# A change to a kernel

A Trainium2 kernel in raw Bass. Each change is traced through the code before it is run; then its result is given, and at the end why.

## The inputs

From the reference program:

~~~python
kernel_name = 'mk_xattn_ffn_d1_seqx_r2_3bedf5'
~~~

The reference program's inputs, by name, type and shape:

~~~text
x: float32 [4, 2048, 512]
ctx_1024: float32 [4, 154, 512]
L0_xattn_Wq: float32 [512, 1024]
L0_xattn_Wkv: float32 [512, 2048]
L0_xattn_Wout: float32 [1024, 512]
L0_xattn_bout: float32 [512]
L0_ffn_w1: float32 [2048, 512]
L0_ffn_b1: float32 [2048]
L0_ffn_w2: float32 [512, 2048]
L0_ffn_b2: float32 [512]
L0_ffn_gamma: float32 [512]
L0_ffn_beta: float32 [512]
~~~

## The kernel

This version passes the check below.

~~~python
import concourse.bass as bass
from concourse import mybir
from contextlib import ExitStack
FP32 = mybir.dt.float32
BF16 = mybir.dt.bfloat16
I16 = mybir.dt.int16
ALU = mybir.AluOpType
ACT = mybir.ActivationFunctionType
AX = mybir.AxisListType
P = 128
B, S, D = 4, 2048, 512
HID = 2048
KV = 154
INNER = 1024
T = B * S // P
KD, KH, KI = D // P, HID // P, INNER // P
HALF = HID // 2
BODY = 8
TURNS = T // BODY
TAIL = KV - P
NB = B * (TAIL + 1)
WELEMS = HID * D
EPS = 1e-5
QMAX = 127.0
OFFSET = 2 ** 14
ROUND = 1.5 * 2 ** 23
MAGIC = ROUND + OFFSET
def block_program(nc, x, ctxT, wvT, wout, bout, w1T, b1, w2T, b2, gamma, beta, out, tail_rows):
    es = ExitStack()
    with es:
        def sb(name, shape, dt=FP32):
            return es.enter_context(nc.sbuf_tensor(name, shape, dt))
        def ps(name, shape, dt=FP32):
            return es.enter_context(nc.psum_tensor(name, shape, dt))
        def sem(name):
            return es.enter_context(nc.semaphore(name))
        w1q = sb("w1q", [P, KD, HID], BF16)
        w2q = sb("w2q", [P, KH, D], BF16)
        gamma_b = sb("gamma_b", [P, D])
        beta_b = sb("beta_b", [P, D])
        b2_b = sb("b2_b", [P, D])
        bout_b = sb("bout_b", [P, D])
        b1_b = sb("b1_b", [P, HID])
        attn = sb("attn", [P, 4 * B, D])
        ident = sb("ident", [P, P], BF16)
        x1 = sb("x1", [P, 8, D])
        xb = sb("xb", [P, 8, D])
        hx = sb("hx", [P, 4, D])
        xqT = sb("xqT", [P, 2, KD, P], BF16)
        hid = sb("hid", [P, 2, HID])
        hround = sb("hround", [P, 2, HID])
        hqT = sb("hqT", [P, 2, KH, P], BF16)
        y = sb("y", [P, 4, D])
        stat6 = sb("stat6", [P, 8, 6])
        mv = sb("mv", [P, 8, 2])
        var_e = sb("var_e", [P, 8])
        rstd = sb("rstd", [P, 8])
        xmax = sb("xmax", [P, 8])
        xstep = sb("xstep", [P, 8])
        xscale = sb("xscale", [P, 8])
        xdeq = sb("xdeq", [P, 8])
        hmax = sb("hmax", [P, 8])
        hstep = sb("hstep", [P, 8])
        hscale = sb("hscale", [P, 8])
        hdeq = sb("hdeq", [P, 8])
        neg_half = sb("neg_half", [P, 1])
        flat = xb[:, 2:8, :].rearrange("p r n -> p (r n)")
        ctx = flat[:, 0:KD * B * KV].rearrange("p (k n) -> p k n", k=KD)
        ctx_tail = flat[:, KD * B * KV:KD * (B * KV + NB)]\
            .rearrange("p (k n) -> p k n", k=KD)
        raw = sb("raw", [P, 2 * KI, D])
        wv_raw, wout_raw = raw[:, 0:KI, :], raw[:, KI:2 * KI, :]
        w2_raw = raw[:, :, :].rearrange("p k n -> p (k n)")
        w1_raw = [hid, hround]
        wvo = hqT[:, :, :, :].rearrange("p a k n -> p (a k n)").bitcast(FP32)\
            .rearrange("p (k n) -> p k n", k=KD)
        tail_out = y[0:NB, 0, :]
        pick_mean = y[0:NB, 1, 0:P]
        wpart = sb("wpart", [P, 2, 16])
        wsum = sb("wsum", [P, 2])
        wmean = sb("wmean", [P, 2])
        wscale = sb("wscale", [P, 2])
        ones = sb("ones", [P, P])
        p_ffn1 = ps("p_ffn1", [P, HID])
        p_hT = ps("p_hT", [P, KH, P], BF16)
        p_xT = ps("p_xT", [P, KD, 2 * P], BF16)
        p_y = ps("p_y", [P, D])
        p_mean = p_xT[:, :, :].rearrange("p k n -> p (k n)").bitcast(FP32)
        p_wsum = p_hT[:, :, :].rearrange("p k n -> p (k n)").bitcast(FP32)
        ins_loaded = [sem(f"ins_loaded{i}") for i in range(KI)]
        ctx_loaded = sem("ctx_loaded")
        w1_loaded = [sem(f"w1_loaded{k}") for k in range(2)]
        w2_loaded = [sem(f"w2_loaded{k}") for k in range(4)]
        vec_loaded = sem("vec_loaded")
        b1_loaded = sem("b1_loaded")
        ones_set, ident_set = sem("ones_set"), sem("ident_set")
        wvo_done, wvo_copied = sem("wvo_done"), sem("wvo_copied")
        ctx_means, tail_gathered = sem("ctx_means"), sem("tail_gathered")
        attn_done, attn_copied = sem("attn_done"), sem("attn_copied")
        mean_done, mean_copied = sem("mean_done"), sem("mean_copied")
        pick_set = sem("pick_set")
        tail_stored = sem("tail_stored")
        attn_spread = [sem(f"attn_spread{b}") for b in range(B)]
        wparts_done = [sem(f"wparts_done{j}") for j in range(2)]
        wsum_done = [sem(f"wsum_done{j}") for j in range(2)]
        wtotal_done = [sem(f"wtotal_done{j}") for j in range(2)]
        wmean_done = [sem(f"wmean_done{j}") for j in range(2)]
        wscale_done = [sem(f"wscale_done{j}") for j in range(2)]
        wround_done = [sem(f"wround_done{j}") for j in range(2)]
        wclip_done = [sem(f"wclip_done{j}") for j in range(2)]
        wround_dve = [sem(f"wround_dve{j}") for j in range(2)]
        wclip_dve = [sem(f"wclip_dve{j}") for j in range(2)]
        wq_ready = [sem(f"wq_ready{j}") for j in range(2)]
        x_loaded = [sem(f"x_loaded{r}") for r in range(8)]
        x1_ready, xb_ready = sem("x1_ready"), sem("xb_ready")
        bn_done, stats_ready = sem("bn_done"), sem("stats_ready")
        var_e_done, rstd_ready = sem("var_e_done"), sem("rstd_ready")
        xstd_done, xgamma_done, xnormed = sem("xstd_done"), sem("xgamma_done"), sem("xnormed")
        xmax_done, xstep_done, xscale_ready = sem("xmax_done"), sem("xstep_done"), sem("xscale_ready")
        xdeq_ready, xround_done = sem("xdeq_ready"), sem("xround_done")
        xT_done, xqT_ready = sem("xT_done"), sem("xqT_ready")
        ffn1_done, bias_done, gelu_done = sem("ffn1_done"), sem("bias_done"), sem("gelu_done")
        hmax_done, hstep_done, hscale_ready = sem("hmax_done"), sem("hstep_done"), sem("hscale_ready")
        hdeq_ready, hround_done = sem("hdeq_ready"), sem("hround_done")
        hT_done, hqT_ready = sem("hT_done"), sem("hqT_ready")
        ffn2_done, y_ready = sem("ffn2_done"), sem("y_ready")
        y_stored = [sem(f"y_stored{r}") for r in range(4)]
        def col(t, c):
            return t[:, c % 8:c % 8 + 1]
        def live(i, c, ahead):
            return not isinstance(i, int) or 0 <= BODY * i + c + ahead < T
        def run(eng, step, before=None):
            for c in range(BODY):
                if before and c in before:
                    before[c]()
                step(0, c)
            with eng.Fori(1, TURNS - 1) as i:
                for c in range(BODY):
                    step(i, c)
            for c in range(BODY):
                step(TURNS - 1, c)
            for c in range(3):
                step(TURNS, c)
        def w_piece(j, n):
            return w1_raw[n // 2][:, n % 2, :] if j == 0 else w2_raw[:, n * HID:(n + 1) * HID]
        def wq_piece(j, n):
            return w1q[:, n, :] if j == 0 else w2q[:, 4 * n:4 * n + 4, :].rearrange("p k n -> p (k n)")
        block = es.enter_context(nc.Block())
        @block.sync
        def _(sp):
            def load_x(t):
                sp.dma_start(x1[:, t, :], x[t * P:(t + 1) * P, :]).then_inc(x_loaded[t], 16)
            for k in range(KI):
                sp.dma_start(wv_raw[:, k, :], wvT[k * P:(k + 1) * P, :]).then_inc(ins_loaded[k], 16)
            sp.dma_start(bout_b[:, :], bout.partition_broadcast(P)).then_inc(vec_loaded, 16)
            for k in range(2):
                for h in range(2):
                    sp.dma_start(w1_raw[k][:, h, :], w1T[(2 * k + h) * P:(2 * k + h + 1) * P, :])\
                        .then_inc(w1_loaded[k], 16)
            for v, t in ((gamma_b, gamma), (beta_b, beta), (b2_b, b2)):
                sp.dma_start(v[:, :], t.partition_broadcast(P)).then_inc(vec_loaded, 16)
            for t in range(6):
                load_x(t)
            def load_w2(k):
                sp.dma_start(raw[:, 4 * k:4 * k + 4, :],
                             w2T[k * 4 * P:(k + 1) * 4 * P, :].rearrange("(k p) n -> p k n", p=P))\
                    .then_inc(w2_loaded[k], 16)
            def spread_tail(b):
                mean = tail_rows[B * TAIL + b, :]
                sp.dma_start(attn[0:TAIL, 4 * b + 1, :], tail_rows[b * TAIL:(b + 1) * TAIL, :])\
                    .then_inc(attn_spread[b], 16)
                sp.dma_start(attn[TAIL:P, 4 * b + 1, :], mean.partition_broadcast(P - TAIL))\
                    .then_inc(attn_spread[b], 16)
                for r in ((2, 3) if b else (3,)):
                    sp.dma_start(attn[:, 4 * b + r, :], mean.partition_broadcast(P))\
                        .then_inc(attn_spread[b], 16)
            sp.wait_ge(wvo_done, 4)
            load_w2(0)
            load_w2(1)
            sp.wait_ge(attn_copied, 1)
            sp.dma_start(tail_rows, tail_out).then_inc(tail_stored, 16)
            load_w2(2)
            sp.wait_ge(tail_stored, 16)
            spread_tail(0)
            load_w2(3)
            load_x(6)
            load_x(7)
            sp.dma_start(b1_b[:, :], b1.partition_broadcast(P)).then_inc(b1_loaded, 16)
            for b in range(1, B):
                spread_tail(b)
            def step(i, c):
                s = BODY * i + c
                if live(i, c, 8):
                    sp.wait_ge(xb_ready, s + 1)
                    sp.dma_start(x1[:, c, :], x[bass.ds((s + 8) * P, P), :]).then_inc(x_loaded[c], 16)
                if live(i, c, -3):
                    sp.wait_ge(y_ready, s - 2)
                    sp.dma_start(out[bass.ds((s - 3) * P, P), :], y[:, (c - 3) % 4, :])\
                        .then_inc(y_stored[(c - 3) % 4], 16)
            run(sp, step)
            for r in range(4):
                sp.wait_ge(y_stored[r], 16 * (T // 4))
        @block.gpsimd
        def _(pool):
            pool.memset(ones[:, :], 1.0).then_inc(ones_set, 1)
            pool.memset(neg_half[:, :], -0.5).then_inc(ones_set, 1)
            pool.memset(ident[:, :], 0.0).then_inc(ident_set, 1)
            pool.wait_ge(ident_set, 1)
            pool.affine_select(out=ident[:, :], in_=ident[:, :], compare_op=ALU.not_equal, fill=1.0,
                               base=0, pattern=[[-1, P]], channel_multiplier=1).then_inc(ident_set, 1)
            pool.memset(pick_mean, 0.0).then_inc(pick_set, 1)
            pool.wait_ge(pick_set, 1)
            pool.affine_select(out=pick_mean, in_=pick_mean, compare_op=ALU.not_equal, fill=1.0,
                               base=-(B * TAIL), pattern=[[0, P]], channel_multiplier=1).then_inc(pick_set, 1)
            def add_attention(i, c):
                tok, r = (i, c + 2) if c + 2 < BODY else (i + 1, c + 2 - BODY)
                if isinstance(tok, int):
                    tok = tok % TURNS
                at = 2 * tok + r if r < 2 else 4 * (tok // 2) + 2
                if isinstance(tok, int):
                    a = attn[:, at, :]
                else:
                    a = attn[:, bass.ds(at, 1), :].rearrange("p a n -> p (a n)")
                pool.tensor_tensor(x1[:, c, :], x1[:, c, :], a, ALU.add).then_inc(x1_ready, 1)
            def factor(t, c):
                pool.tensor_scalar(col(var_e, c), mv[:, c % 8, 1:2], 1.0 + EPS, EPS * EPS,
                                   ALU.mult, ALU.add).then_inc(var_e_done, 1)
                pool.wait_ge(var_e_done, t + 1)
                pool.tensor_tensor(col(rstd, c), col(var_e, c), neg_half[:, :], ALU.pow)\
                    .then_inc(rstd_ready, 1)
            def affine(t, c):
                h = hx[:, c % 4, :]
                pool.wait_ge(xstd_done, t + 1)
                pool.tensor_tensor(h, h, gamma_b[:, :], ALU.mult).then_inc(xgamma_done, 1)
                pool.wait_ge(xgamma_done, t + 1)
                pool.tensor_tensor(h, h, beta_b[:, :], ALU.add).then_inc(xnormed, 1)
            def round_h(t, c):
                pool.wait_ge(xscale_ready, t + 1)
                pool.tensor_tensor(col(xdeq, c), col(xstep, c), wmean[:, 0:1], ALU.mult)\
                    .then_inc(xdeq_ready, 1)
                h = hx[:, c % 4, :]
                pool.tensor_scalar(h, h, col(xscale, c), MAGIC, ALU.mult, ALU.add)\
                    .then_inc(xround_done, 1)
            def add_b2(t, c, slot_used):
                pool.wait_ge(xstd_done, t + 1)
                if slot_used:
                    pool.wait_ge(y_ready, t - 7)
                pool.tensor_tensor(xb[:, c % 8, :], x1[:, c % 8, :], b2_b[:, :], ALU.add)\
                    .then_inc(xb_ready, 1)
            def first_sum(t):
                pool.wait_ge(x_loaded[t], 16)
                add_attention(0, t)
            def first_factor(t):
                pool.wait_ge(stats_ready, t + 1)
                factor(t, t)
            pool.wait_ge(ones_set, 2)
            pool.wait_ge(mean_copied, 1)
            first_sum(0)
            first_sum(1)
            first_factor(0)
            pool.wait_ge(vec_loaded, 64)
            affine(0, 0)
            first_factor(1)
            pool.wait_ge(wmean_done[0], 1)
            round_h(0, 0)
            affine(1, 1)
            first_sum(2)
            round_h(1, 1)
            first_sum(3)
            first_factor(2)
            affine(2, 2)
            first_sum(4)
            first_factor(3)
            add_b2(0, 0, False)
            first_sum(5)
            add_b2(1, 1, False)
            def step(i, c):
                s = BODY * i + c
                if live(i, c, 1) and live(i, c, -1):
                    round_h(s + 1, c + 1)
                n, r = i + (c + 6) // BODY, (c + 6) % BODY
                if live(i, c, -2):
                    pool.wait_ge(hstep_done, s - 1)
                    if not live(i, c, -3):
                        pool.wait_ge(wmean_done[1], 1)
                if live(i, c, 6):
                    pool.wait_ge(x_loaded[r], 16 * (n + 1))
                if live(i, c, 4):
                    pool.wait_ge(stats_ready, s + 5)
                if live(i, c, -2):
                    pool.tensor_tensor(col(hdeq, c - 2), col(hstep, c - 2), wmean[:, 1:2], ALU.mult)\
                        .then_inc(hdeq_ready, 1)
                if live(i, c, 6):
                    add_attention(n, r)
                if live(i, c, 4):
                    factor(s + 4, c + 4)
                if live(i, c, 2):
                    add_b2(s + 2, c + 2, live(i, c, -6))
                if live(i, c, 3):
                    affine(s + 3, c + 3)
            def rest_of_attention():
                pool.wait_ge(attn_copied, 1 + B)
                for b in range(B):
                    pool.wait_ge(attn_spread[b], 64 if b else 48)
            before = {0: lambda: pool.wait_ge(attn_copied, 1 + B),
                      1: rest_of_attention}
            run(pool, step, before)
        @block.scalar
        def _(act):
            for k in range(KI):
                act.dma_start(wout_raw[:, k, :], wout[k * P:(k + 1) * P, :]).then_inc(ins_loaded[k], 16)
            act.dma_start(ctx[:, :, :], ctxT.rearrange("(k p) n -> p k n", p=P)).then_inc(ctx_loaded, 16)
            for m in range(KD):
                act.wait_ge(wvo_done, m + 1)
                nc.scalar.activation(wvo[:, m, :], p_ffn1[:, m * D:(m + 1) * D], ACT.Copy)\
                    .then_inc(wvo_copied, 1)
            def round_weights(j):
                act.wait_ge(wscale_done[j], 1)
                for n in range(2):
                    w = w_piece(j, n)
                    nc.scalar.activation(w, w, ACT.Copy, scale=wscale[:, j:j + 1], bias=ROUND)\
                        .then_inc(wround_done[j], 1)
            def put_out(j, n):
                act.wait_ge(wclip_done[j], n + 1)
                nc.scalar.activation(wq_piece(j, n), w_piece(j, n), ACT.Copy, bias=-ROUND)\
                    .then_inc(wq_ready[j], 1)
            def evac_x(t, c):
                act.wait_ge(xT_done, t + 1)
                nc.scalar.activation(xqT[:, c % 2, :, :], p_xT[:, :, 0:P].bitcast(I16),
                                     ACT.Copy, bias=-float(OFFSET)).then_inc(xqT_ready, 1)
            round_weights(0)
            put_out(0, 0)
            act.wait_ge(mean_done, 1)
            nc.scalar.activation(attn[:, 2, :], p_mean, ACT.Copy).then_inc(mean_copied, 1)
            put_out(0, 1)
            for n in range(8):
                if n % 2 == 0:
                    act.wait_ge(w2_loaded[n // 2], 16)
                if n >= 1:
                    act.wait_ge(wparts_done[1], n)
                nc.scalar.activation(y[:, 2:4, :], raw[:, 2 * n:2 * n + 2, :], ACT.Abs,
                                     accum_out=wpart[:, 1, n:n + 1]).then_inc(wparts_done[1], 1)
                if n == 6:
                    evac_x(0, 0)
            round_weights(1)
            def step(i, c):
                s = BODY * i + c
                if live(i, c, -2):
                    for h in range(2):
                        act.wait_ge(hT_done, 2 * (s - 2) + h + 1)
                        if h == 0 and live(i, c, -4):
                            act.wait_ge(ffn2_done, s - 3)
                        nc.scalar.activation(hqT[:, c % 2, 8 * h:8 * h + 8, :],
                                             p_hT[:, 8 * h:8 * h + 8, :].bitcast(I16),
                                             ACT.Copy, bias=-float(OFFSET)).then_inc(hqT_ready, 1)
                if live(i, c, -1):
                    act.wait_ge(hscale_ready, s)
                    if live(i, c, -3):
                        act.wait_ge(hT_done, 2 * (s - 2))
                    nc.scalar.activation(hround[:, (c - 1) % 2, :], hid[:, (c - 1) % 2, :], ACT.Copy,
                                         scale=col(hscale, c - 1), bias=MAGIC).then_inc(hround_done, 1)
                if live(i, c, 0):
                    act.wait_ge(bias_done, 2 * s + 1)
                    g = hid[:, c % 2, 0:HALF]
                    nc.scalar.activation(g, g, ACT.Gelu).then_inc(gelu_done, 1)
                if live(i, c, 1):
                    if live(i, c, -1):
                        act.wait_ge(ffn1_done, 2 * s)
                    evac_x(s + 1, c + 1)
                if live(i, c, 0):
                    act.wait_ge(bias_done, 2 * s + 2)
                    g = hid[:, c % 2, HALF:HID]
                    nc.scalar.activation(g, g, ACT.Gelu).then_inc(gelu_done, 1)
            def finish_w2():
                for n in range(2):
                    put_out(1, n)
            run(act, step, {1: finish_w2})
        @block.vector
        def _(dve):
            dve.wait_ge(ctx_loaded, 16)
            for b in range(B):
                nc.vector.tensor_reduce(ctx_tail[:, :, B * TAIL + b], ctx[:, :, b * KV:(b + 1) * KV], AX.X, ALU.add)\
                    .then_inc(ctx_means, 1)
                nc.vector.tensor_copy(ctx_tail[:, :, b * TAIL:(b + 1) * TAIL],
                                      ctx[:, :, b * KV + P:(b + 1) * KV]).then_inc(tail_gathered, 1)
            dve.wait_ge(ctx_means, B)
            nc.vector.tensor_scalar(ctx_tail[:, :, B * TAIL:NB], ctx_tail[:, :, B * TAIL:NB],
                                    1.0 / KV, None, ALU.mult).then_inc(tail_gathered, 1)
            def mean(j, parts):
                dve.wait_ge(wparts_done[j], parts)
                nc.vector.tensor_reduce(wsum[:, j:j + 1], wpart[:, j, 0:parts], AX.X, ALU.add)\
                    .then_inc(wsum_done[j], 1)
                dve.wait_ge(wtotal_done[j], 1)
                nc.vector.tensor_scalar(wmean[:, j:j + 1], p_wsum[:, j * D:j * D + 1], 1.0 / WELEMS, EPS,
                                        ALU.mult, ALU.max).then_inc(wmean_done[j], 1)
                dve.wait_ge(wmean_done[j], 1)
                nc.vector.reciprocal(wscale[:, j:j + 1], wmean[:, j:j + 1]).then_inc(wscale_done[j], 1)
            def round_weights(j):
                dve.wait_ge(wscale_done[j], 1)
                for n in (2, 3):
                    w = w_piece(j, n)
                    nc.vector.tensor_scalar(w, w, wscale[:, j:j + 1], ROUND, ALU.mult, ALU.add)\
                        .then_inc(wround_dve[j], 1)
            def clip(j, n):
                if n < 2:
                    dve.wait_ge(wround_done[j], n + 1)
                else:
                    dve.wait_ge(wround_dve[j], n - 1)
                w = w_piece(j, n)
                nc.vector.tensor_scalar(w, w, ROUND - 1.0, ROUND + 1.0, ALU.max, ALU.min)\
                    .then_inc(wclip_done[j] if n < 2 else wclip_dve[j], 1)
            def put_out(j, n):
                dve.wait_ge(wclip_dve[j], n - 1)
                nc.vector.tensor_scalar(wq_piece(j, n), w_piece(j, n), -ROUND, None, ALU.add)\
                    .then_inc(wq_ready[j], 1)
            for k in range(2):
                dve.wait_ge(w1_loaded[k], 32)
                nc.vector.tensor_reduce(wpart[:, 0, 8 * k:8 * k + 8],
                                        w1_raw[k][:, :, :].rearrange("p h (a n) -> p (h a) n", n=D),
                                        AX.X, ALU.add, apply_absolute_value=True).then_inc(wparts_done[0], 8)
            mean(0, 16)
            round_weights(0)
            clip(0, 0)
            dve.wait_ge(vec_loaded, 16)
            dve.wait_ge(attn_done, 1)
            nc.vector.tensor_tensor(tail_out, p_y[0:NB, :], bout_b[0:NB, :], ALU.add).then_inc(attn_copied, 1)
            def attn_rows(b):
                dve.wait_ge(attn_done, b + 2)
                nc.vector.tensor_tensor(attn[:, 4 * b, :], p_ffn1[:, b * D:(b + 1) * D], bout_b[:, :], ALU.add)\
                    .then_inc(attn_copied, 1)
            def standardise(t, c):
                nc.vector.tensor_scalar(hx[:, c % 4, :], x1[:, c % 8, :],
                                        mv[:, c % 8, 0:1], col(rstd, c),
                                        ALU.subtract, ALU.mult).then_inc(xstd_done, 1)
            def h_max(t, c):
                dve.wait_ge(xnormed, t + 1)
                nc.vector.tensor_reduce(col(xmax, c), hx[:, c % 4, :], AX.X, ALU.max,
                                        apply_absolute_value=True).then_inc(xmax_done, 1)
            def h_step(t, c):
                dve.wait_ge(xmax_done, t + 1)
                nc.vector.tensor_scalar(col(xstep, c), col(xmax, c), EPS, 1.0 / QMAX,
                                        ALU.max, ALU.mult).then_inc(xstep_done, 1)
            def statistics(t, c):
                dve.wait_ge(x1_ready, t + 1)
                nc.vector.bn_stats(stat6[:, c % 8, :], x1[:, c % 8, :]).then_inc(bn_done, 1)
            def first_stats(t):
                statistics(t, t)
                dve.wait_ge(bn_done, t + 1)
                nc.vector.bn_aggr(mv[:, t, :], stat6[:, t, :]).then_inc(stats_ready, 1)
            def first_standardise(t):
                dve.wait_ge(rstd_ready, t + 1)
                standardise(t, t)
            def first_scale(t):
                h_max(t, t)
                h_step(t, t)
                dve.wait_ge(xstep_done, t + 1)
                nc.vector.reciprocal(col(xscale, t), col(xstep, t)).then_inc(xscale_ready, 1)
            clip(0, 1)
            clip(0, 2)
            attn_rows(0)
            first_stats(0)
            clip(0, 3)
            first_stats(1)
            first_standardise(0)
            put_out(0, 2)
            attn_rows(1)
            first_standardise(1)
            first_scale(0)
            put_out(0, 3)
            attn_rows(2)
            first_stats(2)
            first_scale(1)
            first_standardise(2)
            attn_rows(3)
            mean(1, 8)
            first_stats(3)
            first_stats(4)
            round_weights(1)
            dve.wait_ge(b1_loaded, 16)
            def finish_w2():
                for n in range(4):
                    clip(1, n)
                for n in (2, 3):
                    put_out(1, n)
            def bias(i, c, s, h):
                dve.wait_ge(ffn1_done, 2 * s + h + 1)
                nc.vector.scalar_tensor_tensor(hid[:, c % 2, h * HALF:(h + 1) * HALF],
                                               p_ffn1[:, h * HALF:(h + 1) * HALF], col(xdeq, c),
                                               b1_b[:, h * HALF:(h + 1) * HALF], ALU.mult, ALU.add)\
                    .then_inc(bias_done, 1)
            def step(i, c):
                s = BODY * i + c
                if live(i, c, 3):
                    dve.wait_ge(rstd_ready, s + 4)
                    if live(i, c, -1):
                        dve.wait_ge(xT_done, s)
                    standardise(s + 3, c + 3)
                if live(i, c, -3):
                    dve.wait_ge(ffn2_done, s - 2)
                    dve.wait_ge(hdeq_ready, s - 2)
                    dve.wait_ge(xb_ready, s - 2)
                    if live(i, c, -7):
                        dve.wait_ge(y_stored[(c - 3) % 4], 16 * (2 * i + (c - 3) // 4))
                    nc.vector.scalar_tensor_tensor(y[:, (c - 3) % 4, :], p_y[:, :], col(hdeq, c - 3),
                                                   xb[:, (c - 3) % 8, :], ALU.mult, ALU.add)\
                        .then_inc(y_ready, 1)
                if live(i, c, -1):
                    dve.wait_ge(gelu_done, 2 * s)
                    nc.vector.tensor_reduce(col(hmax, c - 1), hid[:, (c - 1) % 2, :], AX.X, ALU.max,
                                            apply_absolute_value=True).then_inc(hmax_done, 1)
                if live(i, c, -1):
                    dve.wait_ge(hmax_done, s)
                    nc.vector.tensor_scalar(col(hstep, c - 1), col(hmax, c - 1), EPS, 1.0 / QMAX,
                                            ALU.max, ALU.mult).then_inc(hstep_done, 1)
                    dve.wait_ge(hstep_done, s)
                    nc.vector.reciprocal(col(hscale, c - 1), col(hstep, c - 1)).then_inc(hscale_ready, 1)
                if live(i, c, 0):
                    dve.wait_ge(xdeq_ready, s + 1)
                    if live(i, c, -2):
                        dve.wait_ge(hround_done, s - 1)
                    bias(i, c, s, 0)
                if live(i, c, 2):
                    h_max(s + 2, c + 2)
                if live(i, c, 5):
                    statistics(s + 5, c + 5)
                if live(i, c, 2):
                    h_step(s + 2, c + 2)
                if live(i, c, 0):
                    bias(i, c, s, 1)
                if live(i, c, 2):
                    dve.wait_ge(xstep_done, s + 3)
                    if live(i, c, 5):
                        dve.wait_ge(bn_done, s + 6)
                    nc.vector.reciprocal(col(xscale, c + 2), col(xstep, c + 2)).then_inc(xscale_ready, 1)
                if live(i, c, 5):
                    nc.vector.bn_aggr(mv[:, (c + 5) % 8, :], stat6[:, (c + 5) % 8, :]).then_inc(stats_ready, 1)
            run(dve, step, {1: finish_w2})
        @block.tensor
        def _(pe):
            for k in range(KI):
                pe.wait_ge(ins_loaded[k], 32)
                for m in range(KD):
                    mm = nc.tensor.matmul(p_ffn1[:, m * D:(m + 1) * D], wv_raw[:, k, m * P:(m + 1) * P],
                                          wout_raw[:, k, :], start=(k == 0), stop=(k == KI - 1))
                    if k == KI - 1:
                        mm.then_inc(wvo_done, 1)
            pe.wait_ge(ones_set, 1)
            pe.wait_ge(wsum_done[0], 1)
            nc.tensor.matmul(p_wsum[:, 0:1], ones[:, :], wsum[:, 0:1], start=True, stop=True)\
                .then_inc(wtotal_done[0], 1)
            pe.wait_ge(tail_gathered, B + 1)
            for k in range(KD):
                pe.wait_ge(wvo_copied, k + 1)
                mm = nc.tensor.matmul(p_y[0:NB, :], ctx_tail[:, k, :], wvo[:, k, :],
                                      start=(k == 0), stop=(k == KD - 1))
            mm.then_inc(attn_done, 1)
            for b in range(B):
                for k in range(KD):
                    mm = nc.tensor.matmul(p_ffn1[:, b * D:(b + 1) * D], ctx[:, k, b * KV:b * KV + P],
                                          wvo[:, k, :], start=(k == 0), stop=(k == KD - 1))
                    if b == 0 and k == 1:
                        pe.wait_ge(pick_set, 2)
                        pe.wait_ge(attn_copied, 1)
                        nc.tensor.matmul(p_mean, pick_mean, tail_out, start=True, stop=True)\
                            .then_inc(mean_done, 1)
                mm.then_inc(attn_done, 1)
            pe.wait_ge(ident_set, 2)
            def transpose_h(t, c):
                pe.wait_ge(xround_done, t + 1)
                low = hx[:, c % 4, :].bitcast(BF16).rearrange("p (n two) -> p n two", two=2)[:, :, 0]
                for k in range(KD):
                    tr = nc.tensor.transpose(p_xT[:, k, 0:P], low[:, k * P:(k + 1) * P], ident[:, :])
                tr.then_inc(xT_done, 1)
            transpose_h(0, 0)
            pe.wait_ge(wsum_done[1], 1)
            nc.tensor.matmul(p_wsum[:, D:D + 1], ones[:, :], wsum[:, 1:2], start=True, stop=True)\
                .then_inc(wtotal_done[1], 1)
            def step(i, c):
                s = BODY * i + c
                if live(i, c, -2):
                    pe.wait_ge(hround_done, s - 1)
                    if not live(i, c, -3):
                        pe.wait_ge(wmean_done[1], 1)
                    else:
                        pe.wait_ge(hqT_ready, 2 * (s - 2))
                    low = hround[:, c % 2, :].bitcast(BF16).rearrange("p (n two) -> p n two", two=2)[:, :, 0]
                    for k in range(KH):
                        tr = nc.tensor.transpose(p_hT[:, k, :], low[:, k * P:(k + 1) * P], ident[:, :])
                        if k % 8 == 7:
                            tr.then_inc(hT_done, 1)
                if live(i, c, 0):
                    if not live(i, c, -1):
                        pe.wait_ge(wq_ready[0], KD)
                    pe.wait_ge(xqT_ready, s + 1)
                    for n in range(4):
                        if not live(i, c, -1):
                            pe.wait_ge(attn_copied, 2 + n)
                        if n % 2 == 0 and live(i, c, -1):
                            pe.wait_ge(bias_done, 2 * (s - 1) + n // 2 + 1)
                        for k in range(KD):
                            mm = nc.tensor.matmul(p_ffn1[:, n * D:(n + 1) * D], xqT[:, c % 2, k, :],
                                                  w1q[:, k, n * D:(n + 1) * D], start=(k == 0), stop=(k == KD - 1))
                        if n % 2 == 1:
                            mm.then_inc(ffn1_done, 1)
                if live(i, c, 1):
                    pe.wait_ge(xqT_ready, s + 1)
                    transpose_h(s + 1, c + 1)
                if live(i, c, -2):
                    if not live(i, c, -3):
                        pe.wait_ge(wq_ready[1], 4)
                    else:
                        pe.wait_ge(y_ready, s - 2)
                    for k in range(KH):
                        if k % 8 == 0:
                            pe.wait_ge(hqT_ready, 2 * (s - 2) + k // 8 + 1)
                        mm = nc.tensor.matmul(p_y[:, :], hqT[:, c % 2, k, :], w2q[:, k, :],
                                              start=(k == 0), stop=(k == KH - 1))
                    mm.then_inc(ffn2_done, 1)
            run(pe, step)
def kernel(x, ctx_1024, L0_xattn_Wq, L0_xattn_Wkv, L0_xattn_Wout, L0_xattn_bout,
           L0_ffn_w1, L0_ffn_b1, L0_ffn_w2, L0_ffn_b2, L0_ffn_gamma, L0_ffn_beta):
    import numpy as np
    import concourse.bacc as bacc
    from concourse.bass_utils import run_bass_kernel_spmd
    f = np.ascontiguousarray
    ctx = np.asarray(ctx_1024)
    arrays = {
        "x": f(np.roll(np.asarray(x).reshape(B * S, D), -2 * P, axis=0)),
        "ctxT": f(ctx.reshape(B * KV, D).T),
        "wvT": f(np.asarray(L0_xattn_Wkv)[:, INNER:].T),
        "wout": f(np.asarray(L0_xattn_Wout)),
        "bout": f(np.asarray(L0_xattn_bout)),
        "w1T": f(np.asarray(L0_ffn_w1).T),
        "b1": f(np.asarray(L0_ffn_b1)),
        "w2T": f(np.asarray(L0_ffn_w2).T),
        "b2": f(np.asarray(L0_ffn_b2)),
        "gamma": f(np.asarray(L0_ffn_gamma)),
        "beta": f(np.asarray(L0_ffn_beta)),
    }
    nc = bacc.Bacc("TRN2", target_bir_lowering=False, num_devices=1)
    args = {n: nc.dram_tensor(n, a.shape, mybir.dt.from_np(a.dtype), kind="ExternalInput").ap()
            for n, a in arrays.items()}
    out = nc.dram_tensor("out", (B * S, D), FP32, kind="ExternalOutput").ap()
    tail_rows = nc.dram_tensor("tail_rows", (NB, D), FP32, kind="Internal").ap()
    block_program(nc, out=out, tail_rows=tail_rows, **args)
    r = run_bass_kernel_spmd(nc, [arrays], core_ids=[0])
    return np.roll(np.asarray(r.results[0]["out"]), 2 * P, axis=0).reshape(B, S, D)
~~~

## The check

Each version is built for the chip and then run in the instruction-level simulator with its race detector on. The run must end, and the outputs must be finite and agree with the reference within bounds. A version can fail by a data race, a semaphore race, a deadlock, NaN or inf, wrong values, a read of memory that it has not written, or a refusal by the build. The simulator fills memory that was never written with NaN and refuses most reads of bytes that still belong to an earlier tile. The race detector takes semaphore waits and drains, with what follows from them, as order. Queue order serves between TensorE's matmuls and transposes, except in the row-tile case below; on another engine it does not order a compute instruction's write after an earlier compute instruction's read, whatever the distance. It also counts as data races, when nothing orders them, two engines on one PSUM bank and 32-partition quadrant, reads included; two matmuls from different row tiles of one tiling mode into one bank and quadrant; and two Pool instructions in which different Q7 cores both read or both write the same 16 partitions, the cores being counted from each operand's start partition. A wait on an engine's compute instruction covers its earlier compute instructions. Most reads of SBUF or PSUM bytes last written under another tensor's name are refused, padding included.

## Change 1, to the kernel above

~~~diff
--- before.py
+++ after.py
@@ -106,10 +106,8 @@
         wtotal_done = [sem(f"wtotal_done{j}") for j in range(2)]
         wmean_done = [sem(f"wmean_done{j}") for j in range(2)]
         wscale_done = [sem(f"wscale_done{j}") for j in range(2)]
-        wround_done = [sem(f"wround_done{j}") for j in range(2)]
-        wclip_done = [sem(f"wclip_done{j}") for j in range(2)]
+        wround_act = [sem(f"wround_act{j}") for j in range(2)]
         wround_dve = [sem(f"wround_dve{j}") for j in range(2)]
-        wclip_dve = [sem(f"wclip_dve{j}") for j in range(2)]
         wq_ready = [sem(f"wq_ready{j}") for j in range(2)]
         x_loaded = [sem(f"x_loaded{r}") for r in range(8)]
         x1_ready, xb_ready = sem("x1_ready"), sem("xb_ready")
@@ -129,10 +127,8 @@
             return t[:, c % 8:c % 8 + 1]
         def live(i, c, ahead):
             return not isinstance(i, int) or 0 <= BODY * i + c + ahead < T
-        def run(eng, step, before=None):
-            for c in range(BODY):
-                if before and c in before:
-                    before[c]()
+        def run(eng, step, first=0):
+            for c in range(first, BODY):
                 step(0, c)
             with eng.Fori(1, TURNS - 1) as i:
                 for c in range(BODY):
@@ -175,17 +171,15 @@
                     sp.dma_start(attn[:, 4 * b + r, :], mean.partition_broadcast(P))\
                         .then_inc(attn_spread[b], 16)
             sp.wait_ge(wvo_done, 4)
-            load_w2(0)
-            load_w2(1)
+            for k in range(4):
+                load_w2(k)
+            sp.dma_start(b1_b[:, :], b1.partition_broadcast(P)).then_inc(b1_loaded, 16)
             sp.wait_ge(attn_copied, 1)
             sp.dma_start(tail_rows, tail_out).then_inc(tail_stored, 16)
-            load_w2(2)
             sp.wait_ge(tail_stored, 16)
             spread_tail(0)
-            load_w2(3)
             load_x(6)
             load_x(7)
-            sp.dma_start(b1_b[:, :], b1.partition_broadcast(P)).then_inc(b1_loaded, 16)
             for b in range(1, B):
                 spread_tail(b)
             def step(i, c):
@@ -241,6 +235,9 @@
                 h = hx[:, c % 4, :]
                 pool.tensor_scalar(h, h, col(xscale, c), MAGIC, ALU.mult, ALU.add)\
                     .then_inc(xround_done, 1)
+            def hidden_deq(t, c):
+                pool.tensor_tensor(col(hdeq, c), col(hstep, c), wmean[:, 1:2], ALU.mult)\
+                    .then_inc(hdeq_ready, 1)
             def add_b2(t, c, slot_used):
                 pool.wait_ge(xstd_done, t + 1)
                 if slot_used:
@@ -263,48 +260,50 @@
             first_factor(1)
             pool.wait_ge(wmean_done[0], 1)
             round_h(0, 0)
-            affine(1, 1)
             first_sum(2)
             round_h(1, 1)
             first_sum(3)
             first_factor(2)
-            affine(2, 2)
             first_sum(4)
+            round_h(2, 2)
             first_factor(3)
+            first_sum(5)
+            first_factor(4)
+            round_h(3, 3)
+            pool.wait_ge(wmean_done[1], 1)
+            pool.wait_ge(hstep_done, 1)
+            hidden_deq(0, 0)
+            affine(4, 4)
+            first_sum(6)
+            first_factor(5)
             add_b2(0, 0, False)
-            first_sum(5)
             add_b2(1, 1, False)
+            pool.wait_ge(attn_copied, 1 + B)
+            for b in range(B):
+                pool.wait_ge(attn_spread[b], 64 if b else 48)
+            first_sum(7)
             def step(i, c):
                 s = BODY * i + c
-                if live(i, c, 1) and live(i, c, -1):
+                if live(i, c, 1) and live(i, c, -3):
                     round_h(s + 1, c + 1)
                 n, r = i + (c + 6) // BODY, (c + 6) % BODY
-                if live(i, c, -2):
+                if live(i, c, -3):
                     pool.wait_ge(hstep_done, s - 1)
-                    if not live(i, c, -3):
-                        pool.wait_ge(wmean_done[1], 1)
                 if live(i, c, 6):
                     pool.wait_ge(x_loaded[r], 16 * (n + 1))
                 if live(i, c, 4):
                     pool.wait_ge(stats_ready, s + 5)
-                if live(i, c, -2):
-                    pool.tensor_tensor(col(hdeq, c - 2), col(hstep, c - 2), wmean[:, 1:2], ALU.mult)\
-                        .then_inc(hdeq_ready, 1)
+                if live(i, c, -3):
+                    hidden_deq(s - 2, c - 2)
                 if live(i, c, 6):
                     add_attention(n, r)
                 if live(i, c, 4):
                     factor(s + 4, c + 4)
-                if live(i, c, 2):
-                    add_b2(s + 2, c + 2, live(i, c, -6))
+                if live(i, c, 0):
+                    add_b2(s, c, live(i, c, -8))
                 if live(i, c, 3):
                     affine(s + 3, c + 3)
-            def rest_of_attention():
-                pool.wait_ge(attn_copied, 1 + B)
-                for b in range(B):
-                    pool.wait_ge(attn_spread[b], 64 if b else 48)
-            before = {0: lambda: pool.wait_ge(attn_copied, 1 + B),
-                      1: rest_of_attention}
-            run(pool, step, before)
+            run(pool, step, 2)
         @block.scalar
         def _(act):
             for k in range(KI):
@@ -314,25 +313,18 @@
                 act.wait_ge(wvo_done, m + 1)
                 nc.scalar.activation(wvo[:, m, :], p_ffn1[:, m * D:(m + 1) * D], ACT.Copy)\
                     .then_inc(wvo_copied, 1)
-            def round_weights(j):
+            def round_weights(j, n):
                 act.wait_ge(wscale_done[j], 1)
-                for n in range(2):
-                    w = w_piece(j, n)
-                    nc.scalar.activation(w, w, ACT.Copy, scale=wscale[:, j:j + 1], bias=ROUND)\
-                        .then_inc(wround_done[j], 1)
-            def put_out(j, n):
-                act.wait_ge(wclip_done[j], n + 1)
-                nc.scalar.activation(wq_piece(j, n), w_piece(j, n), ACT.Copy, bias=-ROUND)\
-                    .then_inc(wq_ready[j], 1)
+                nc.scalar.activation(wq_piece(j, n).bitcast(I16), w_piece(j, n), ACT.Copy,
+                                     scale=wscale[:, j:j + 1]).then_inc(wround_act[j], 1)
             def evac_x(t, c):
                 act.wait_ge(xT_done, t + 1)
                 nc.scalar.activation(xqT[:, c % 2, :, :], p_xT[:, :, 0:P].bitcast(I16),
                                      ACT.Copy, bias=-float(OFFSET)).then_inc(xqT_ready, 1)
-            round_weights(0)
-            put_out(0, 0)
+            round_weights(0, 0)
+            round_weights(0, 1)
             act.wait_ge(mean_done, 1)
             nc.scalar.activation(attn[:, 2, :], p_mean, ACT.Copy).then_inc(mean_copied, 1)
-            put_out(0, 1)
             for n in range(8):
                 if n % 2 == 0:
                     act.wait_ge(w2_loaded[n // 2], 16)
@@ -342,7 +334,8 @@
                                      accum_out=wpart[:, 1, n:n + 1]).then_inc(wparts_done[1], 1)
                 if n == 6:
                     evac_x(0, 0)
-            round_weights(1)
+            round_weights(1, 0)
+            round_weights(1, 1)
             def step(i, c):
                 s = BODY * i + c
                 if live(i, c, -2):
@@ -371,10 +364,7 @@
                     act.wait_ge(bias_done, 2 * s + 2)
                     g = hid[:, c % 2, HALF:HID]
                     nc.scalar.activation(g, g, ACT.Gelu).then_inc(gelu_done, 1)
-            def finish_w2():
-                for n in range(2):
-                    put_out(1, n)
-            run(act, step, {1: finish_w2})
+            run(act, step)
         @block.vector
         def _(dve):
             dve.wait_ge(ctx_loaded, 16)
@@ -395,23 +385,16 @@
                                         ALU.mult, ALU.max).then_inc(wmean_done[j], 1)
                 dve.wait_ge(wmean_done[j], 1)
                 nc.vector.reciprocal(wscale[:, j:j + 1], wmean[:, j:j + 1]).then_inc(wscale_done[j], 1)
-            def round_weights(j):
+            def round_weights(j, n):
                 dve.wait_ge(wscale_done[j], 1)
-                for n in (2, 3):
-                    w = w_piece(j, n)
-                    nc.vector.tensor_scalar(w, w, wscale[:, j:j + 1], ROUND, ALU.mult, ALU.add)\
-                        .then_inc(wround_dve[j], 1)
+                nc.vector.tensor_scalar(wq_piece(j, n).bitcast(I16), w_piece(j, n), wscale[:, j:j + 1], None,
+                                        ALU.mult).then_inc(wround_dve[j], 1)
             def clip(j, n):
                 if n < 2:
-                    dve.wait_ge(wround_done[j], n + 1)
+                    dve.wait_ge(wround_act[j], n + 1)
                 else:
                     dve.wait_ge(wround_dve[j], n - 1)
-                w = w_piece(j, n)
-                nc.vector.tensor_scalar(w, w, ROUND - 1.0, ROUND + 1.0, ALU.max, ALU.min)\
-                    .then_inc(wclip_done[j] if n < 2 else wclip_dve[j], 1)
-            def put_out(j, n):
-                dve.wait_ge(wclip_dve[j], n - 1)
-                nc.vector.tensor_scalar(wq_piece(j, n), w_piece(j, n), -ROUND, None, ALU.add)\
+                nc.vector.tensor_scalar(wq_piece(j, n), wq_piece(j, n).bitcast(I16), -1.0, 1.0, ALU.max, ALU.min)\
                     .then_inc(wq_ready[j], 1)
             for k in range(2):
                 dve.wait_ge(w1_loaded[k], 32)
@@ -419,8 +402,9 @@
                                         w1_raw[k][:, :, :].rearrange("p h (a n) -> p (h a) n", n=D),
                                         AX.X, ALU.add, apply_absolute_value=True).then_inc(wparts_done[0], 8)
             mean(0, 16)
-            round_weights(0)
-            clip(0, 0)
+            round_weights(0, 2)
+            round_weights(0, 3)
+            clip(0, 2)
             dve.wait_ge(vec_loaded, 16)
             dve.wait_ge(attn_done, 1)
             nc.vector.tensor_tensor(tail_out, p_y[0:NB, :], bout_b[0:NB, :], ALU.add).then_inc(attn_copied, 1)
@@ -455,39 +439,66 @@
                 h_step(t, t)
                 dve.wait_ge(xstep_done, t + 1)
                 nc.vector.reciprocal(col(xscale, t), col(xstep, t)).then_inc(xscale_ready, 1)
-            clip(0, 1)
-            clip(0, 2)
-            attn_rows(0)
-            first_stats(0)
-            clip(0, 3)
-            first_stats(1)
-            first_standardise(0)
-            put_out(0, 2)
-            attn_rows(1)
-            first_standardise(1)
-            first_scale(0)
-            put_out(0, 3)
-            attn_rows(2)
-            first_stats(2)
-            first_scale(1)
-            first_standardise(2)
-            attn_rows(3)
-            mean(1, 8)
-            first_stats(3)
-            first_stats(4)
-            round_weights(1)
-            dve.wait_ge(b1_loaded, 16)
-            def finish_w2():
-                for n in range(4):
-                    clip(1, n)
-                for n in (2, 3):
-                    put_out(1, n)
-            def bias(i, c, s, h):
+            def first_affine(t):
+                h = hx[:, t, :]
+                dve.wait_ge(xstd_done, t + 1)
+                nc.vector.tensor_tensor(h, h, gamma_b[:, :], ALU.mult).then_inc(xgamma_done, 1)
+                dve.wait_ge(xgamma_done, t + 1)
+                nc.vector.tensor_tensor(h, h, beta_b[:, :], ALU.add).then_inc(xnormed, 1)
+            def bias(c, s, h):
                 dve.wait_ge(ffn1_done, 2 * s + h + 1)
                 nc.vector.scalar_tensor_tensor(hid[:, c % 2, h * HALF:(h + 1) * HALF],
                                                p_ffn1[:, h * HALF:(h + 1) * HALF], col(xdeq, c),
                                                b1_b[:, h * HALF:(h + 1) * HALF], ALU.mult, ALU.add)\
                     .then_inc(bias_done, 1)
+            def gelu_max(t, c):
+                dve.wait_ge(gelu_done, 2 * (t + 1))
+                nc.vector.tensor_reduce(col(hmax, c), hid[:, c % 2, :], AX.X, ALU.max,
+                                        apply_absolute_value=True).then_inc(hmax_done, 1)
+                dve.wait_ge(hmax_done, t + 1)
+                nc.vector.tensor_scalar(col(hstep, c), col(hmax, c), EPS, 1.0 / QMAX,
+                                        ALU.max, ALU.mult).then_inc(hstep_done, 1)
+                dve.wait_ge(hstep_done, t + 1)
+                nc.vector.reciprocal(col(hscale, c), col(hstep, c)).then_inc(hscale_ready, 1)
+            clip(0, 3)
+            clip(0, 0)
+            clip(0, 1)
+            attn_rows(0)
+            first_stats(0)
+            first_stats(1)
+            first_standardise(0)
+            attn_rows(1)
+            first_scale(0)
+            first_standardise(1)
+            first_affine(1)
+            first_scale(1)
+            attn_rows(2)
+            first_stats(2)
+            mean(1, 8)
+            attn_rows(3)
+            first_standardise(2)
+            first_affine(2)
+            dve.wait_ge(b1_loaded, 16)
+            dve.wait_ge(xdeq_ready, 1)
+            bias(0, 0, 0)
+            round_weights(1, 2)
+            bias(0, 0, 1)
+            first_scale(2)
+            round_weights(1, 3)
+            first_stats(3)
+            gelu_max(0, 0)
+            for n in (0, 1, 2, 3):
+                clip(1, n)
+            dve.wait_ge(xdeq_ready, 2)
+            bias(1, 1, 0)
+            bias(1, 1, 1)
+            first_standardise(3)
+            first_affine(3)
+            first_scale(3)
+            for t in (4, 5):
+                first_stats(t)
+            first_standardise(4)
+            first_stats(6)
             def step(i, c):
                 s = BODY * i + c
                 if live(i, c, 3):
@@ -505,20 +516,12 @@
                                                    xb[:, (c - 3) % 8, :], ALU.mult, ALU.add)\
                         .then_inc(y_ready, 1)
                 if live(i, c, -1):
-                    dve.wait_ge(gelu_done, 2 * s)
-                    nc.vector.tensor_reduce(col(hmax, c - 1), hid[:, (c - 1) % 2, :], AX.X, ALU.max,
-                                            apply_absolute_value=True).then_inc(hmax_done, 1)
-                if live(i, c, -1):
-                    dve.wait_ge(hmax_done, s)
-                    nc.vector.tensor_scalar(col(hstep, c - 1), col(hmax, c - 1), EPS, 1.0 / QMAX,
-                                            ALU.max, ALU.mult).then_inc(hstep_done, 1)
-                    dve.wait_ge(hstep_done, s)
-                    nc.vector.reciprocal(col(hscale, c - 1), col(hstep, c - 1)).then_inc(hscale_ready, 1)
+                    gelu_max(s - 1, c - 1)
                 if live(i, c, 0):
                     dve.wait_ge(xdeq_ready, s + 1)
                     if live(i, c, -2):
                         dve.wait_ge(hround_done, s - 1)
-                    bias(i, c, s, 0)
+                    bias(c, s, 0)
                 if live(i, c, 2):
                     h_max(s + 2, c + 2)
                 if live(i, c, 5):
@@ -526,7 +529,7 @@
                 if live(i, c, 2):
                     h_step(s + 2, c + 2)
                 if live(i, c, 0):
-                    bias(i, c, s, 1)
+                    bias(c, s, 1)
                 if live(i, c, 2):
                     dve.wait_ge(xstep_done, s + 3)
                     if live(i, c, 5):
@@ -534,7 +537,7 @@
                     nc.vector.reciprocal(col(xscale, c + 2), col(xstep, c + 2)).then_inc(xscale_ready, 1)
                 if live(i, c, 5):
                     nc.vector.bn_aggr(mv[:, (c + 5) % 8, :], stat6[:, (c + 5) % 8, :]).then_inc(stats_ready, 1)
-            run(dve, step, {1: finish_w2})
+            run(dve, step, 2)
         @block.tensor
         def _(pe):
             for k in range(KI):
~~~

### Trace

1. The diff in order.
- Semaphores: `wround_done`, `wclip_done`, `wclip_dve` go; `wround_act` comes.
- `run` loses `before`, gains `first`; Pool and Vector start at 2, the others at 0.
- SP: all four `load_w2` and the `b1_b` load move ahead of `attn_copied`.
- Pool: `hidden_deq`; a longer prologue; `add_b2` moves from s+2 to s; `live` bounds shift.
- Scalar: weights rounded straight into `wq_piece(...).bitcast(I16)`; `put_out` gone.
- Vector: the same rounding, clip int16 to bf16 in place; `first_affine`, `gelu_max`, a prologue covering steps 0 and 1.

2. Weight path. `w1q[:, n, :]` is 2048 bf16 per partition, and its I16 view has the same size. |w|/mean rounds to a small integer, then the clip reads I16 and writes bf16 at the same addresses, element for element. Does the in-place form break at 4x? Input and output coincide fully, so each port writes only what it already read. Rounding to int16 on write is what `evac_x` does not exercise (exact values there); the Trainium skill does not say how a conversion rounds. If it is to nearest even, it equals the ROUND trick. `wq_ready[0]` reaches 4 by four clips, and `wq_ready[1]` likewise; PE waits for KD = 4 and 4. All increments come from Vector.

3. Waits lost on buffers `hid`, `hround`. For j=0 the sources are `w1_raw`: pieces 0,1 in `hid`, 2,3 in `hround`. First overwrite of `hid` is `bias(0,0,0)` on Vector. Scalar's reads of `hid` (`wround_act[0]` 1,2) are waited for by `clip(0,0)` and `clip(0,1)` earlier on Vector. `hround` is written by Scalar in step 1 after `hscale_ready` 1, and Vector's reads were waited for in `clip(0,2)`, `clip(0,3)`, before that increment. Closed.

4. `raw` for j=1: `load_w2(2)`, `load_w2(3)` overwrite `wout_raw`; `wvo_done` 4 covers all PE reads. `load_w2` now precedes the tail; `w2_raw` is never overwritten. `b1_b` is a fresh buffer.

5. SP order: does `tail_out` (y slot 0) or `pick_mean` (slot 1) meet Scalar's `y[:, 2:4, :]`? No, slots 2 and 3. First `y_ready` writes: step 3 slot 0. Is the DMA read of `tail_out` finished? Pool waits on `attn_spread` before `first_sum(7)`; Vector step 3 has `rstd_ready` and `xb_ready` 1. Step 2 waits `rstd_ready` 6 and `xdeq_ready` 3. Step 2's `statistics(7)` waits `x1_ready` 8, which follows the spread waits, which follow `tail_stored`. Step 3 comes after. Closed.

6. `ctx` and `ctx_tail` sit in `flat = xb[:, 2:8]`. `add_b2(0)` and `add_b2(1)` write slots 0,1: free. `add_b2(2)` occurs in Pool step 2, after `attn_copied` 5, so after PE's reads. Closed. `slot_used` is `live(i,c,-8)`: at s=8 waits `y_ready` 1, and t-7 = 1 means slot 0 is consumed. In the Fori `live` is true and s≥8. Good.

7. `attn` slots: `add_attention(0, c)` uses tok,r = (0,c+2) for c<6, else (1,c-6). c=0,1: r=2,3, at=2, `mean_copied`. c=2..5: r=4..7, at=2. So at=2 for c 0..5. c=6: tok 1, r=0, at=2. c=7: at=3, spread, behind the waits. `2*tok+r` for tok=1,r=0 gives 2; consistent with `first_sum(6)` before the waits. Slot 2 is written by Scalar only; `spread_tail(0)` has r=3. Closed.

8. Pool step counts from first=2. Step 2: `live(0,2,-3)` is false, so `round_h(3)` is skipped; the prologue did rounds 0..3. Step 3: `round_h(4)`. Step 2 `hidden_deq` skipped (prologue did 0); step 3 does 1, waiting `hstep_done` 2. `add_attention` from 8; prologue 0..7. `factor` from 6; prologue 0..5. `affine` from 5; prologue 0, 4 on Pool, 1,2,3 on Vector. `add_b2` 0,1, then 2. At the end: `round_h` to T-1=63, at s=62; `hidden_deq` 63 at s=65; `add_b2` 63 at s=63. In the tail steps `live(8,c,-3)` at c=0: 61≥0 true. Complete.

9. Vector counts from first=2. Step 2: `standardise(5)`, prologue 0..4; `gelu_max(1)`, prologue 0; `bias(2)`, prologue 0,1; `h_max(4)`, prologue `first_scale` 0..3; `statistics(7)`, prologue 0..6. Complete. `xstd_done` increments are Vector-ordered.

10. Shared semaphores: `xgamma_done` and `xnormed` are now incremented by Pool (0,4,5..) and Vector (1,2,3). Can a wait be met by the wrong increments? Vector's `first_affine(1)` waits `xgamma_done` 2. It follows `first_scale(0)`, which waits `xnormed` 1, thus Pool's affine(0) is complete. Pool's `affine(4)` waits `xstd_done` 5, then increments `xgamma_done`; `standardise(4)` on Vector comes after `first_scale(3)`, after `xnormed` 4. Vector's `first_affine(3)` waits 4 before then. Pool's affine(4) waits `xgamma_done` 5: 0 through 3 done. Closed.

11. Deadlock walk. Pool: `round_h(0)` needs `xscale_ready` 1, Vector `first_scale(0)` needs `xnormed` 1, done earlier by Pool. But `first_factor(1)` on Pool needs stats 2: Vector has done it. `first_scale(1)` is purely Vector given rstd 2. `first_stats(2)` needs Pool `first_sum(2)`, after `round_h(0)`, which needs `wmean_done[0]`. `round_h(1)` needs xscale 2: before `attn_rows(2)`. `first_standardise(2)` needs `first_factor(2)`: after stats 3. `bias(0)` needs `ffn1_done` 1: PE needs `attn_copied` 5 by n=3; Vector's `attn_rows(3)` precedes. But PE before that waits `wsum_done[1]` for the second total and Vector's `mean(1,8)` needs `wtotal_done[1]`; `transpose_h(0)` needs only `xround_done` 1. Scalar `evac_x(0,0)` sits at n=6 among w2 sums, which `mean(1,8)` awaits: xT done by then. Fine.

12. Pool after `first_sum(4)`: `round_h(2)` needs `first_scale(2)`, after bias(0). `first_factor(3)` needs `first_stats(3)`, after `round_weights(1,3)`; it needs `first_sum(3)`, done. Pool `first_sum(5)`, then `first_factor(4)` needs stats 5. On Vector `first_stats(4)` sits after `gelu_max(0,0)`, clips, `bias(1)`, `first_standardise(3)`, `first_scale(3)`. `rstd_ready` 4 comes from `first_factor(3)`, before. `bias(1)` needs `ffn1_done` 3: PE step 1 needs `xqT_ready` 2. Scalar's `evac_x(1)` in step 0 is after gelu 0, needing `xT_done` 2, PE step 0 after `xround_done` 2. Good. `gelu_max(0)` needs gelu twice: Scalar after `round_weights(1,*)`. `clip(1,0)` fine.
Pool `round_h(3)` after `first_scale(3)`; `hidden_deq(0)`; `affine(4)` needs `standardise(4)`, rstd 5 from `first_factor(4)`; fine. `first_sum(6)` needs `x_loaded[6]`: SP waits only `tail_stored` and `attn_copied`. `first_stats(5)` needs `first_sum(5)`: before. Vector `first_stats(6)` needs `first_sum(6)`; `first_factor(5)` needs stats 6. Then step 2 rstd 6. Fine.

13. PE step 2 transposes hidden 0 needing `hround_done` 1, Scalar step 1 needing `hscale_ready` 1. `live(0,2,-3)` false: `wmean_done[1]`, a guard for `p_hT`, whose bank D column Vector read. `transpose_h(3)` needs `xround_done` 4. `bias(2)` in Vector step 2 needs `xdeq_ready` 3.

14. Buffer reuse in `hx` and `xqT`. `first_standardise(4)` overwrites `hx` slot 0: needs `transpose_h(0)` finished. Vector has waited `ffn1_done` 1, a later PE instruction. Vector step 2 `standardise(5)` waits `xT_done` 2. `bias(1)` writes p_ffn1-fed `hid` slot 1, pieces read earlier. `hid` slot 0 at `bias(2)` waits `hround_done` 1.

15. `gelu_max(0)` precedes `bias(1)`, and PE `ffn1(1)` waits `bias_done` 1,2: met. `p_ffn1` halves are in different banks (1024 fp32 = 2 banks). `attn_rows` reads of `p_ffn1` are covered by `attn_copied 2+n`. `p_xT` against `p_mean` is the same bank pair: Scalar's `p_mean` read precedes `mean_copied`, which Pool waits for before `round_h`. Closed.

16. `x1` reload: SP waits `xb_ready` s+1; `add_b2(s)` waits `xstd_done`. With `add_b2` at s, Pool step s+2 needs `x_loaded` for s+8, and `xb_ready` s+1 was issued at step s. No cycle. Does SP's reload overwrite `x1` still read by `bn_stats`? That preceded standardise. `y` at step s needs `xb_ready` s-2: Pool step s-3, earlier. `y_ready` s-7 at Pool step s: Vector step s-4 produces it. Closed.

17. Stale `hx` slot column order: `xscale` `col` slots reused after 8 steps, unaffected. `wround_act` is awaited at 1, 2 by one producer. `round_weights(1,0)` on Scalar writes `w2q`, and PE waits `wq_ready[1]` 4.

18. Weighing: the riskiest new access is Vector's `gamma_b` and `beta_b` read in `first_affine`, where Vector itself waited only `vec_loaded` 16. `first_scale(0)` waits `xnormed` 1, from Pool's affine after `vec_loaded` 64, which closes it. But `vec_loaded` 16 itself, for `bout`, is an unaltered wait on a semaphore that four DMAs raise; the passing version has the identical line and issue order. Rounding in the int16 conversion remains the open value question. The forecast is a pass.

Verdict before the run: it passes the check (chance of passing: 77 in 100).

### Result

The version deadlocked.

~~~text
DeadlockException: Deadlock detected!
simulate(): machine quiescent with 6 timeline(s) still parked — deadlock:
  The program has branches, so an instruction said to be still to come may never run.
  Core 0: PL is stuck at I-845 (TensorTensor, kernel.py:239): hstep_done (Sem177) is 64 and must be >= 65. Everything found on this core that adds to it has run; DVE I-2213 (TensorScalarPtr, kernel.py:459) is the last in program order.
  Core 0: ACT is stuck at I-3883 (EventSemaphore, just after kernel.py:346): barrier_Pool_Activation_PE_DVE_SP_release (Sem97) is 0 and must be >= 1. PL I-3892 (EventSemaphore) would add 4, but comes 4 instructions after I-845, where PL is stuck.
  Core 0: SP is stuck at I-3889 (EventSemaphore): barrier_Pool_Activation_PE_DVE_SP_release (Sem97) is 0 and must be >= 1. PL I-3892 (EventSemaphore) would add 4, but comes 4 instructions after I-845, where PL is stuck.
  Core 0: PE is stuck at I-3885 (EventSemaphore, just after kernel.py:619): barrier_Pool_Activation_PE_DVE_SP_release (Sem97) is 0 and must be >= 1. PL I-3892 (EventSemaphore) would add 4, but comes 4 instructions after I-845, where PL is stuck.
  Core 0: DVE is stuck at I-3887 (EventSemaphore, just after kernel.py:515): barrier_Pool_Activation_PE_DVE_SP_release (Sem97) is 0 and must be >= 1. PL I-3892 (EventSemaphore) would add 4, but comes 4 instructions after I-845, where PL is stuck.
~~~

## Trying a fix

The message has Pool (PL) stuck at line 239, the `tensor_tensor` of `hidden_deq`, with `hstep_done` at 64 and 65 wanted. Vector has run all its increments, one per token, and T is 64. The other four engines only wait at the final barrier for Pool. In Pool's `step`, the change replaced `live(i, c, -2)` by `live(i, c, -3)`, to skip token 0, which the prologue now serves. That test also moves the upper end: the closing turn reaches s = 66, where 66 - 3 = 63 is live, so Pool waits for `s - 1` = 65 and would rescale token 64. A repair must bound token s-2 above and still skip s = 2. Both guards get both tests; Pool's `round_h` already joins two such bounds.

~~~diff
--- before.py
+++ after.py
@@ -288,5 +288,5 @@
                     round_h(s + 1, c + 1)
                 n, r = i + (c + 6) // BODY, (c + 6) % BODY
-                if live(i, c, -3):
+                if live(i, c, -2) and live(i, c, -3):
                     pool.wait_ge(hstep_done, s - 1)
                 if live(i, c, 6):
@@ -294,5 +294,5 @@
                 if live(i, c, 4):
                     pool.wait_ge(stats_ready, s + 5)
-                if live(i, c, -3):
+                if live(i, c, -2) and live(i, c, -3):
                     hidden_deq(s - 2, c - 2)
                 if live(i, c, 6):
~~~

With both tests the step serves s = 3 to 65, tokens 1 to 63; with the prologue's token 0 that makes 64 products and a largest wait of 64, which Vector reaches. In the Fori both tests are true, so nothing there changes. No access or semaphore is added. The other engines had already reached the final barrier, so a further deadlock is unlikely. What the deadlock may have hidden is a wrong value, chiefly from the int16 rounding of the weights. Chance of passing: 90 in 100.

The patched version passed the check.

The pass confirms that the closing-trip guard was the fault and that no further deadlock, race or wrong value lay behind it under the check. It does not show a chip's behaviour, on which the patched version was not run. The patch cures the fault: no order is added and no part of the change is given up. Putting the upper bound on the product alone would leave the unmeetable wait.

## Why change 1 failed

`live` tests both ends, `0 <= BODY * i + c + ahead < T`, and `run` closes with three trips past the last row. The old `live(i, c, -2)` named the row that the call served, so it was false on the last trip.

A chip would hang too, since no instruction supplies the increment; the Trainium skill's page on debugging hangs lists unsatisfiable semaphore waits as a cause (not run).

The trace in hindsight. Step 8 went wrong. It wrote "`hidden_deq` 63 at s=65" and "In the tail steps `live(8,c,-3)` at c=0: 61≥0 true. Complete." It tested one tail trip, at the lower bound only, and took coverage of rows 0 to 63 as enough, without asking whether a row too many was done.

Step 15 calls `p_xT` and `p_mean` a "bank pair": 4·256 bf16 elements are 2048 bytes, one bank. Its ordering argument stands. Step 16 says that Vector step s-4 produces `y_ready` s-7; Vector's step v brings `y_ready` to v-2, so it is step s-5, and the step's conclusion holds. Step 1 has all four `load_w2` calls move ahead of `attn_copied`; the first two already stood there. Step 12 leaves out SP's wait for `wvo_done` 4 ahead of `load_x(6)`; PE meets it before `attn_copied` 1 can come, so the conclusion stands.

Step 14's order for `hx` slot 0 holds: `bias(0, 0, 0)` waits for `ffn1_done` 1, after `transpose_h(0, 0)` on PE.

The doubt in step 18 about `vec_loaded` 16 was not reported, and the patched version keeps that line. The value doubt about int16 rounding did not show either: the patched version keeps those conversions and its outputs agreed within bounds.

To carry over. When a two-sided guard such as `live` is shifted to skip work that a prologue has taken over, evaluate it at the last tail trip as well, and compare the count awaited there with the total that the producer ever adds.
